# A change to a kernel

A Trainium2 kernel in raw Bass. Each change is traced through the code before it is run; then its result is given, and at the end why.

## The inputs

From the reference program:

~~~python
kernel_name = 'mk_gnn_resnorm_d4_gnn_r64_fa9f28'
~~~

The reference program's inputs, by name, type and shape:

~~~text
x: float32 [100000, 64]
src: int32 [50000]
dst: int32 [50000]
L1_gnn_W_lin: float32 [64, 64]
L1_gnn_b_lin: float32 [64]
L1_gnn_W_rot: float32 [64, 64]
L1_gnn_b_rot: float32 [64]
L2_gnn_W1: float32 [128, 64]
L2_gnn_b1: float32 [64]
L2_gnn_W2: float32 [128, 64]
L2_gnn_b2: float32 [64]
L2_gnn_W3: float32 [128, 64]
L2_gnn_b3: float32 [64]
L3_gnn_W_pool: float32 [3, 64, 64]
L3_gnn_b_pool: float32 [3, 64]
L3_gnn_W_self: float32 [3, 64, 64]
L3_gnn_W_neigh: float32 [3, 64, 64]
L3_gnn_bias: float32 [3, 64]
~~~

## The kernel

This version passes the check below. Parts that the changes do not touch are left out, as marked.

~~~python
import concourse.bass as bass
from concourse import mybir
from contextlib import ExitStack
P = 128
D = 64
NODES, EDGES = 100000, 50000
PAIRS = 49
GROUPS = 2 * PAIRS
ET, NT = 4, 8
EG, NG = ET * P, NT * P
EDGES_PAD = GROUPS * EG
NODES_PAD = GROUPS * NG
SPARES = EG
COLS = GROUPS * ET
COLS_BUF = COLS + 2 * ET
HI = NODES_PAD // P
HALF = HI // 2
HT = HI // 7
INFO = 4
XW = D + INFO
EPS = 1e-5
FAR = -3.0e38
CREDIT = 2
F32, I32, U32, BF16, F16 = (mybir.dt.float32, mybir.dt.int32, mybir.dt.uint32, mybir.dt.bfloat16, mybir.dt.float16)
ALU, ACT, AX = mybir.AluOpType, mybir.ActivationFunctionType, mybir.AxisListType
class Phase:
# ... lines 27 to 33 stand in the diff
        self.side = side
        self.msg = msg
        self.agg = agg
        self.keep = keep
        self.w, self.bias = w, bias
        self.self_rows, self.resid, self.after, self.out = self_rows, resid, after, out
# ... lines 40 to 45 stand in the diff
    def after(self, ph, g):
        return self.sem, CREDIT + self.at[ph] * self.each + g + 1
class Arrivals:
    def __init__(self, sems, phases, each=1, primed=False):
        self.sems, self.at, self.each, self.primed = sems, {p: n for n, p in enumerate(phases)}, each, primed
    def after(self, ph, i, b):
        return self.sems[b], 16 * self.each * (self.at[ph] * PAIRS + i + 1) + 16 * self.primed
    def before(self, ph, i, b):
        return self.sems[b], 16 * self.each * (self.at[ph] * PAIRS + i) + 16 * self.primed
    def all(self, ph):
        return [self.after(ph, PAIRS - 1, b) for b in range(2)]
def wait(eng, *pairs):
    for sem, value in pairs:
        eng.wait_ge(sem, value)
def settle(eng, pace):
    eng.sem_inc(pace, 1)
def paced(eng, pace, *pairs):
    for pair in pairs:
        wait(eng, pair)
        settle(eng, pace)
def run_skewed(eng, steps):
# ... lines 67 to 76 left out
    for g in range(2 * pairs, GROUPS):
        for ahead, do in steps:
            if g + ahead < GROUPS:
                do(*divmod(g + ahead, 2))
def graph_kernel(nc, x, src_e, dst_e, next_e, src_tiles, dst_rows, prev_rows, w_lin, b_lin, w_rot, b_rot,
                 w1, b1, w2, b2, w3, b3, w_pool, b_pool, w_self, w_neigh, bias, out):
    ctx = ExitStack()
# ... lines 84 to 97 stand in the diff
    side_of = {"same": same_d, "far": far_d}
    def edge_rows(name):
        t = table[name]
        if name in STATES:
            t = t[NODES_PAD:NODES_PAD + EDGES_PAD, :]
        return t.rearrange("(g p j) d -> g p (j d)", p=P, j=ET)
    def node_rows(name):
        t = {"x": x, "out": out}.get(name)
# ... lines 106 to 112 stand in the diff
              node_after="ln", node_out="T2"),
        Phase("l1", fwd="T1", fwd_idx="src_own", side="same", agg=(ALU.mult, ALU.add), w="l1", self_rows="T1",
              bias="l1", after="ln", out="T2", nodes=True, node_self="T2", node_w="w1a", node_bias="b1",
              node_after="relu", node_out="H1"),
        Phase("l2a", fwd="T2", fwd_idx="src_own", scale="inv_out", side="same", agg=(ALU.mult, ALU.add), w="w1",
              self_rows="T2", bias="b1", after="relu", out="H1"),
        Phase("sum1", rev="H1", rev_scale="inv_in", rev_sum="S1"),
        Phase("l2b", fwd="S1", fwd_idx="dst", agg="pass", w="w2", self_rows="H1", bias="b2", after="relu", out="H2",
              nodes=True, node_self="H1", node_q="S1", node_w="w2", node_bias="b2", node_after="relu", node_out="H2"),
        Phase("sum2", fwd="H2", fwd_idx="src_own", scale="inv_all", side="same", agg=(ALU.mult, ALU.add), keep="F3",
              rev="H2", rev_scale="inv_all_dst", rev_sum="S2"),
        Phase("l2c", fwd="S2", fwd_idx="dst", side="F3", agg="add", w="w3", self_rows="H2", resid="T2", bias="b3",
              after="ln", out="T3", nodes=True, node_self="H2", node_q="S2", node_w="w3", node_bias="b3",
              node_resid="T2", node_after="ln", node_out="T3"),
    ]
    for n, (before, name) in enumerate((("T3", "G1"), ("G1", "G2"), ("G2", "FA"))):
        last = n == 2
        PHASES.append(Phase(
            "l3" + "abc"[n], fwd=before, fwd_idx="src_own", side="same", msg=n, agg=(ALU.mult, ALU.max), w=f"conv{n}",
            self_rows=before, resid="T3" if last else None, bias=f"bias{n}", after="ln" if last else "relu", out=name,
            nodes=True, node_self=before, node_w=f"self{n}", node_bias=f"bias{n}", node_resid="T3" if last else None,
            node_after="ln" if last else "relu", node_out="out" if last else name))
    PHASES.append(Phase("scatter", scatter=True))
    def which(test):
        return [p.name for p in PHASES if test(p)]
    with ctx:
        def sb(name, shape, dt=F32):
            return ctx.enter_context(nc.sbuf_tensor(name, shape, dt))
        def sem(name):
            return ctx.enter_context(nc.semaphore(name))
# ... lines 143 to 146 left out
        idx_all = {n: sb(f"idx_{n}", [P, COLS_BUF], U32) for n in ("dst", "src", "src_own", "dst_own", "sum", "out")}
        src_f = sb("src_f", [P, COLS_BUF])
        info_src = sb("info_src", [P, GROUPS, ET, INFO])
        info_dst = sb("info_dst", [P, GROUPS, ET, INFO])
        inv_in = sb("inv_in", [P, GROUPS, ET])
        spare = sb("spare", [P, ET])
        before = sb("before", [P, EG])
        eps = sb("eps", [P, 1])
        zero = sb("zero", [P, 1024])
# ... lines 156 to 162 left out
        stacked = {n: sb(f"stack_{n}", [P, D]) for n in [*STACKS, "centre"]}
        pair = {n: sb(f"pair_{n}", [P, P]) for n in [*PAIRED, "centre"]}
# ... lines 165 to 171 left out
        two = range(2)
        ib = [sb(f"ib{b}", [P, ET], U32) for b in two]
        ib2 = [sb(f"ib2{b}", [P, ET], U32) for b in two]
        ib3 = [sb(f"ib3{b}", [P, ET], U32) for b in two]
        got = [sb(f"got{b}", [P, ET, XW]) for b in two]
        stack = [sb(f"stack{b}", [P, ET, 2 * D]) for b in two]
# ... lines 178 to 188 left out
        res = [sb(f"res{b}", [P, ET, D]) for b in two]
        nrows = [sb(f"nrows{b}", [P, NT, D]) for b in two]
        wide_n = sb("wide_n", [P, 4 * NT * P])
        nstack = [wide_n[:, b * NT * P:(b + 1) * NT * P].rearrange("p (j d) -> p j d", j=NT) for b in two]
        nresid = [sb(f"nresid{b}", [P, NT, D]) for b in two]
        nt = [wide_n[:, (2 + b) * NT * P:(3 + b) * NT * P] for b in two]
# ... lines 195 to 201 stand in the diff
        rev_ph = which(lambda p: p.rev)
        scat_ph = which(lambda p: p.scatter)
        agg_ph = which(lambda p: p.agg)
        edge_ph = which(lambda p: p.w)
        out_ph = which(lambda p: p.out)
        node_ph = which(lambda p: p.nodes)
        msg_ph = which(lambda p: p.msg is not None)
        ln_ph = which(lambda p: p.after in ("ln", "norm_ln"))
        nln_ph = which(lambda p: p.node_after == "ln")
        steps = {}
# ... lines 212 to 223 stand in the diff
                ("biased", which(lambda p: p.bias)), ("nbiased", which(lambda p: p.node_bias)),
                ("resid_added", which(lambda p: p.resid)), ("nresid_added", which(lambda p: p.node_resid)),
                ("var_ready", ln_ph), ("nvar_ready", nln_ph), ("var2_ready", ["l0"]),
                ("rstd_ready", ln_ph), ("nrstd_ready", nln_ph), ("rstd2_ready", ["l0"]),
                ("res_ready", out_ph), ("nres_ready", node_ph)):
            steps[name] = Step(sem(name), phases, 2 if name in ("idx_ready", "idx2_ready") else 0)
        s = steps
        def pairof(name):
            return [sem(f"{name}{b}") for b in two]
# ... lines 233 to 241 left out
        rows_in = Arrivals(pairof("rows_in"), which(lambda p: p.self_rows))
        resid_in = Arrivals(pairof("resid_in"), which(lambda p: p.resid or p.scatter))
        nrows_in = Arrivals(pairof("nrows_in"), node_ph)
        nq_in = Arrivals(pairof("nq_in"), which(lambda p: p.node_q))
        nresid_in = Arrivals(pairof("nresid_in"), which(lambda p: p.node_resid))
        stored = Arrivals(pairof("stored"), which(lambda p: p.out or p.keep), primed=True)
        nstored = Arrivals(pairof("nstored"), node_ph, primed=True)
        added = sem("added")
# ... lines 250 to 268 stand in the diff
        hot_hi = [[sb(f"hot_hi{k}{b}", [P, HI], BF16) for b in two] for k in two]
        count_up = sb("count_up", [P, HI], F16)
        count_i = sb("count_i", [P, HI], I32)
        node_i = sb("node_i", [P, HI], I32)
        edge_i = [sb(f"edge_i{k}", [P, COLS], I32) for k in range(3)]
# ... lines 274 to 279 stand in the diff
        info_t = wide_n[0:HT, 0:7 * P * INFO].rearrange("h (k l f) -> h k l f", k=7, f=INFO)
        xh = [sb(f"xh{b}", [P, NT, XW]) for b in two]
        xh_info = [sb(f"xh_info{b}", [P, NT * INFO]) for b in two]
        drow = sb("drow", [GROUPS, EG], I32)
        prow = sb("prow", [GROUPS, EG], I32)
        same = sb("same", [GROUPS, EG])
# ... lines 286 to 291 left out
        links, sp_pace, pool_pace, pe_pace = sem("links"), sem("sp_pace"), sem("pool_pace"), sem("pe_pace")
# ... lines 293 to 299 left out
        def _(sp):
            for name in steps:
                sp.sem_inc(steps[name].sem, CREDIT)
            for k, a in enumerate((src_e, dst_e, next_e)):
                sp.dma_start(edge_i[k][:, :], a).then_inc(prep_in, 16)
# ... lines 305 to 312 left out
                    sp.dma_start(pair[name][D * k:D * (k + 1), D * k:D * (k + 1)], w).then_inc(consts_in, 16)
            for n in range(3):
                sp.dma_start(pool_w[n][:, :], w_pool[n]).then_inc(consts_in, 16)
# ... lines 316 to 326 stand in the diff
            paced(sp, sp_pace, (masks_ready, 1))
            sp.dma_start(same_d, same[:, :]).then_inc(masks_out, 16)
            sp.dma_start(far_d, far[:, :]).then_inc(masks_out, 16)
            paced(sp, sp_pace, (info_ready, 7))
# ... lines 331 to 363 stand in the diff
                    if p.side:
                        paced(sp, sp_pace, s["agg_ready"].after(ph, g - 2))
                        a = F3[g] if p.side == "F3" else side_of[p.side][bass.ds(g, 1), :].to_broadcast([D, EG])
                        sp.dma_start(side[b][:, :], a).then_inc(side_in.sems[b], 16)
                    if p.resid:
                        paced(sp, sp_pace, s["resid_added"].after(ph, g - 2))
                        sp.dma_start(resid[b][:, :, :].rearrange("p j d -> p (j d)"),
                                     edge_rows(p.resid)[g]).then_inc(resid_in.sems[b], 16)
                    if p.node_resid:
                        paced(sp, sp_pace, s["nresid_added"].after(ph, g - 2))
                        sp.dma_start(nresid[b][:, :, :].rearrange("p j d -> p (j d)"),
                                     node_rows(p.node_resid)[g]).then_inc(nresid_in.sems[b], 16)
                def load_rows(i, b, p=p, ph=ph):
                    g = 2 * i + b
                    if p.self_rows:
                        paced(sp, sp_pace, s["turned"].after(ph, g - 2))
                        sp.dma_start(stack[b][:, :, D:2 * D], edge_rows(p.self_rows)[g].rearrange(
# ... lines 381 to 386 stand in the diff
                            sp.dma_start(nstack[b][:, :, 0:D], node_rows(p.node_q)[g].rearrange(
                                "p (j d) -> p j d", d=D)).then_inc(nq_in.sems[b], 16)
                        else:
# ... lines 390 to 395 stand in the diff
                    if p.out:
                        paced(sp, sp_pace, s["res_ready"].after(ph, g))
                        sp.dma_start(edge_rows(p.out)[g], res[b][:, :, :].rearrange("p j d -> p (j d)")).then_inc(
                            stored.sems[b], 16)
                    if p.nodes:
                        paced(sp, sp_pace, s["nres_ready"].after(ph, g))
                        sp.dma_start(node_rows(p.node_out)[g],
                                     nres[b][:, :, :].rearrange("p j d -> p (j d)")).then_inc(nstored.sems[b], 16)
                def load_res(i, b, ph=ph):
                    if not isinstance(i, int) or i > 0:
                        paced(sp, sp_pace, scattered.before(ph, i, b))
                    sp.dma_start(res[b][:, :, :].rearrange("p j d -> p (j d)"),
                                 edge_rows("FA")[2 * i + b]).then_inc(resid_in.sems[b], 16)
# ... lines 409 to 418 left out
        def _(pool):
# ... lines 420 to 433 left out
            nc.gpsimd.affine_select(out=before[:, 3 * P:EG], in_=ones[:, :], compare_op=ALU.is_gt, fill=0.0, base=0,
                                    pattern=[[-1, P]], channel_multiplier=1)
            nc.gpsimd.iota(count_i[:, :], pattern=[[1, HI]], base=0, channel_multiplier=0)
# ... lines 437 to 442 stand in the diff
                def gather(i, b, p=p, ph=ph):
                    g = 2 * i + b
                    if p.fwd:
                        wait(pool, s["idx_ready"].after(ph, g))
                        if ph in s["got_used"].at:
                            wait(pool, s["got_used"].after(ph, g - 2))
                        else:
                            wait(pool, s["turned"].after(ph, g - 2))
# ... lines 451 to 457 stand in the diff
                            pool.indirect_dma_start(
                                to, None, table[p.fwd],
                                bass.IndirectOffsetOnAxis(ib[b][:, j:j + 1], 0)).then_inc(gathered(ph).sems[b], 16)
                        if p.rev:
                            pool.indirect_dma_start(
                                got2[b][:, j, :], None, table[p.rev],
                                bass.IndirectOffsetOnAxis(ib2[b][:, j:j + 1], 0)).then_inc(gathered_rev.sems[b], 16)
                def put(i, b, p=p, ph=ph):
                    g = 2 * i + b
                    if p.rev:
                        wait(pool, s["summed_ready"].after(ph, g), s["idx3_ready"].after(ph, g))
                        pool.wait_ge(added, 16 * (COLS * rev_ph.index(ph) + ET * g) + 16)
# ... lines 470 to 474 left out
                if p.scatter:
                    def scatter(i, b, ph=ph):
# ... lines 477 to 479 left out
                        for j in range(ET):
                            pool.indirect_dma_start(
                                out, bass.IndirectOffsetOnAxis(ib[b][:, j:j + 1], 0),
                                res[b][:, j, :], None, bounds_check=NODES_PAD - 1,
                                oob_is_err=False).then_inc(scattered.sems[b], 16)
# ... lines 485 to 501 left out
        def _(pe):
            T = nc.tensor
            pe.wait_ge(pool_built, 2)
            wait(pe, (dve_chain, 1))
# ... lines 506 to 508 left out
            T.matmul(bank[4][:, 0:P], hot_lo[0][0][:, :], hot_lo[0][0][:, :], start=True,
                     stop=True).then_inc(hot_used, 2)
            with pe.Fori(0, COLS // 2) as i:
                for b in two:
                    pe.wait_ge(hot_ready, 2 * i + b + 1)
# ... lines 514 to 518 left out
                    last.then_inc(hot_used, 1)
            pe.wait_ge(hot_ready, COLS + 1)
# ... lines 521 to 532 left out
            for k in range(7):
                if k >= 2:
                    pe.wait_ge(info_ready, k - 1)
                for f in range(INFO):
                    last = T.transpose(bank[k % 2][0:HT, f * P:(f + 1) * P], field[f][:, k * HT:(k + 1) * HT], eye[:, :])
                last.then_inc(pe_chain, 1)
            pe.wait_ge(consts_in, 16 * N_CONSTS)
            for n, p in enumerate(PHASES):
                ph = p.name
                def turn(i, b, p=p, ph=ph):
                    g = 2 * i + b
                    if p.agg:
                        wait(pe, s["got_used"].after(ph, g) if p.scale else gathered(ph).after(ph, i, b))
                        if p.self_rows:
                            wait(pe, rows_in.after(ph, i, b))
                        wait(pe, s["got_t_ready"].after(ph, g - 2))
                        if ph in s["own_t_ready"].at:
                            wait(pe, s["own_t_ready"].after(ph, g - 2))
                        settle(pe, pe_pace)
                        width = 2 * D if p.self_rows else D
# ... lines 553 to 555 left out
                def turn_nodes(i, b, p=p, ph=ph):
                    g = 2 * i + b
                    if p.nodes:
                        wait(pe, nrows_in.after(ph, i, b), s["nt_ready"].after(ph, g - 1))
# ... lines 560 to 567 left out
                def combine(i, b, p=p, ph=ph):
                    g = 2 * i + b
                    if p.w:
                        if p.agg == "pass":
                            wait(pe, s["got_t_ready"].after(ph, g))
                        else:
                            wait(pe, s["agg_ready"].after(ph, g), s["own_t_ready"].after(ph, g))
                        wait(pe, s["biased" if p.bias else "res_ready"].after(ph, g - 2))
# ... lines 576 to 581 left out
                def combine_nodes(i, b, p=p, ph=ph):
                    g = 2 * i + b
                    if p.nodes:
                        wait(pe, s["nt_ready"].after(ph, g), s["nbiased" if p.node_bias else "nres_ready"].after(ph, g - (2 if ph == "own" else 1)))
# ... lines 586 to 590 left out
                        else:
                            for j in range(NT // 2):
                                cols = slice(j * P, (j + 1) * P)
# ... lines 594 to 596 left out
                def message(i, b, p=p, ph=ph):
                    g = 2 * i + b
                    if p.msg is not None:
                        wait(pe, s["got_t_ready"].after(ph, g), s["msg_ready"].after(ph, g - 1))
# ... lines 601 to 615 left out
        def _(act):
            A = nc.scalar
# ... lines 618 to 622 left out
            act.wait_ge(dve_chain, 2)
            act.wait_ge(pool_built, 2)
            A.activation(tmp[:, :], field[0][:, :], ACT.Sqrt).then_inc(act_chain, 1)
            act.wait_ge(dve_chain, 3)
            A.copy(eps[0:1, :], eps[0:1, :]).then_inc(act_chain, 1)
            for k in range(7):
                act.wait_ge(pe_chain, 3 + k)
                A.copy(info_t[:, k, :, :].rearrange("h l f -> h f l"),
                       bank[k % 2][0:HT, :].rearrange("h (f l) -> h f l", f=INFO)).then_inc(info_ready, 1)
            for n, p in enumerate(PHASES):
                ph = p.name
                def evacuate(i, b, p=p, ph=ph):
                    g = 2 * i + b
                    if p.agg:
# ... lines 637 to 640 left out
                        A.copy(to.rearrange("c (q j) -> c j q", j=ET),
                               bank[b][0:P if whole else D, :].rearrange("c (j q) -> c j q", j=ET)).then_inc(
                                   s["got_t_ready"].sem, 1)
                def evacuate_own(i, b, p=p, ph=ph):
                    g = 2 * i + b
                    if ph in s["own_t_ready"].at:
                        wait(act, s["turned"].after(ph, g), s["out_summed"].after(ph, g - 2))
                        A.copy(key[b][D:P, :].rearrange("c (q j) -> c j q", j=ET),
                               bank[b][D:P, :].rearrange("c (j q) -> c j q", j=ET)).then_inc(
                                   s["own_t_ready"].sem, 1)
                def evacuate_nodes(i, b, p=p, ph=ph):
                    g = 2 * i + b
                    if p.nodes:
                        wait(act, s["nturned"].after(ph, g), s["nout_summed"].after(ph, g - 2))
# ... lines 655 to 660 stand in the diff
                        wait(act, s["msg_summed"].after(ph, g), s["agg_ready"].after(ph, g - 2))
                        A.activation(msg_t[b][:, :], bank[2][0:D, :], ACT.Relu,
                                     bias=b_pool_col[:, p.msg:p.msg + 1]).then_inc(s["msg_ready"].sem, 1)
                    if p.rev:
                        wait(act, s["deduped"].after(ph, g))
                        if not isinstance(i, int) or i > 0:
                            act.wait_ge(added, 16 * (COLS * rev_ph.index(ph) + ET * (g - 1)) + 16)
                        A.copy(summed[b][:, :, :].rearrange("p j d -> p (j d)"),
                               bank[2][:, 0:ET * D]).then_inc(s["summed_ready"].sem, 1)
                def squares(i, b, p=p, ph=ph):
                    g = 2 * i + b
                    if p.w:
                        if p.after == "relu":
                            wait(act, s["biased"].after(ph, g))
                            A.activation(res[b][:, :, :], res[b][:, :, :], ACT.Relu).then_inc(s["res_ready"].sem, 1)
                        else:
# ... lines 677 to 679 left out
                            wait(act, s["out_summed" if p.after == "norm_ln" else "resid_added" if p.resid
                                      else "biased"].after(ph, g), s["var_ready"].after(ph, g - 2))
                            A.activation(sq[b][:, :, :], a, ACT.Square).then_inc(s["squared"].sem, 1)
                def squares_nodes(i, b, p=p, ph=ph):
                    g = 2 * i + b
                    if p.nodes:
                        if p.node_after == "relu":
                            wait(act, s["nbiased"].after(ph, g))
                            A.activation(nres[b][:, :, :], nres[b][:, :, :], ACT.Relu).then_inc(s["nres_ready"].sem, 1)
                        else:
# ... lines 690 to 692 left out
                            wait(act, s["nout_summed" if not p.node_bias else "nresid_added" if p.node_resid
                                      else "nbiased"].after(ph, g), s["nvar_ready"].after(ph, g - 2))
                            A.activation(nsq[b][:, :, :], a, ACT.Square).then_inc(s["nsquared"].sem, 1)
                def roots(i, b, p=p, ph=ph):
                    g = 2 * i + b
                    if ph in s["std_ready"].at:
                        v = "var2" if p.after == "norm_ln" else "var"
                        wait(act, s[v + "_ready"].after(ph, g), s["rstd_ready"].after(ph, g - 1))
                        A.activation(stat["std"][:, :], stat[v][:, :], ACT.Sqrt, bias=eps[:, 0:1],
                                     scale=1.0 / D).then_inc(s["std_ready"].sem, 1)
                def roots_nodes(i, b, p=p, ph=ph):
                    g = 2 * i + b
                    if ph in s["nstd_ready"].at:
                        wait(act, s["nvar_ready"].after(ph, g), s["nrstd_ready"].after(ph, g - 1))
                        A.activation(nstat["std"][:, :], nstat["var"][:, :], ACT.Sqrt, bias=eps[:, 0:1],
# ... lines 708 to 714 stand in the diff
            link_count = [0]
            def link(ins):
                link_count[0] += 1
                ins.then_inc(links, 1)
                dve.wait_ge(links, link_count[0])
            V.memset(hot_lo[0][0][:, :], 0.0)
            for name in idx_all:
                V.memset(idx_all[name][:, COLS:COLS_BUF], 0)
            V.memset(hot_hi[0][0][:, :], 0.0).then_inc(dve_chain, 1)
            wait(dve, (prep_in, 16 * 5), (pool_built, 2))
            link(V.tensor_copy(count_up[:, :], count_i[:, :]))
            for k in two:
                link(V.tensor_scalar(shifted[:, :], edge_i[k][:, :], P - 1, None, ALU.bitwise_and))
# ... lines 728 to 747 stand in the diff
            link(V.tensor_scalar(dst_f[:, :], dst_f[:, :], float(NODES_PAD), None, ALU.subtract))
            link(V.tensor_tensor(dst_f[:, :], dst_f[:, :], last_f[:, :], ALU.mult))
            link(V.tensor_scalar(idx_all["out"][:, 0:COLS], dst_f[:, :], float(NODES_PAD), None, ALU.add))
            link(V.tensor_copy(spare[:, :], part_i[:, :]))
            link(V.tensor_tensor(same[:, :], drow[:, :], prow[:, :], ALU.is_equal))
            V.tensor_scalar(far[:, :], same[:, :], 1.0, -FAR, ALU.subtract, ALU.mult).then_inc(masks_ready, 1)
            dve.wait_ge(act_chain, 1)
            V.tensor_scalar(field[0][:, :], deg[1][:, :], 1.0, None, ALU.max).then_inc(dve_chain, 1)
# ... lines 756 to 761 left out
            for h in two:
                cols = slice(h * HALF, (h + 1) * HALF)
# ... lines 764 to 766 left out
            for h in two:
                cols = slice(h * HALF, (h + 1) * HALF)
# ... lines 769 to 776 left out
            V.reciprocal(field[0][:, :], tmp[:, :]).then_inc(dve_chain, 1)
# ... lines 778 to 781 left out
                link(V.tensor_copy(stacked["centre"][half, :], eye[half, half]))
                link(V.tensor_copy(pair["centre"][half, half], eye[half, half]))
            link(V.tensor_tensor(stacked["l1"][D:P, :], stacked["l1"][D:P, :], eye[D:P, D:P], ALU.add))
            link(V.tensor_tensor(pair["rot"][:, :], pair["rot"][:, :], eye[:, :], ALU.add))
            for w, halves in ((stacked["centre"], 1), (stacked["l1"], 1), (stacked["w3"], 1), (stacked["conv2"], 1),
                              (pair["centre"], 2), (pair["rot"], 2), (pair["self2"], 2), (brow["l1"], 1),
                              (brow["b3"], 1), (brow["bias2"], 1)):
                a = w[:, :].rearrange("p (k d) -> p k d", d=D)
                m = row_mean[:, 0:halves]
# ... lines 791 to 801 stand in the diff
                ph = p.name
                def fetch_idx(g, b, p=p, ph=ph):
                    cols = bass.ds(g * ET, ET)
                    if p.fwd or p.scatter:
                        V.tensor_copy(ib[b][:, :], idx_all["out" if p.scatter else p.fwd_idx][:, cols]).then_inc(
                            s["idx_ready"].sem, 1)
                    if p.rev:
                        V.tensor_copy(ib2[b][:, :], idx_all["dst_own"][:, cols]).then_inc(s["idx2_ready"].sem, 1)
                def receive(i, b, p=p, ph=ph):
# ... lines 811 to 815 left out
                    if p.fwd:
                        wait(dve, gathered(ph).after(ph, i, b))
                    if p.rev:
# ... lines 819 to 842 stand in the diff
                                        ALU.mult).then_inc(s["got2_used"].sem, 1)
                        wait(dve, srow_in.after(ph, i, b))
                        for k in range(ET):
                            last = V.tensor_scalar(equal[b][:, k, 0:(k + 1) * P], src_row[b][:, 0:(k + 1) * P],
                                                   src_f[:, bass.ds(g * ET + k, 1)], None, ALU.is_equal)
                        last.then_inc(s["equal_ready"].sem, 1)
                        if not isinstance(i, int) or i > 0:
                            dve.wait_ge(added, 16 * (COLS * rev_ph.index(ph) + ET * (g - 1)) + 16)
                        V.tensor_copy(ib3[b][:, :], idx_all["sum"][:, cols]).then_inc(s["idx3_ready"].sem, 1)
                def rank(i, b, p=p, ph=ph):
                    g = 2 * i + b
                    cols = bass.ds(g * ET, ET)
                    wait(dve, srow_in.after(ph, i, b))
                    for k in range(ET):
                        last = V.scalar_tensor_tensor(
# ... lines 858 to 861 left out
                    V.tensor_tensor(dup[:, 1, :], spare[:, :], src_f[:, cols], ALU.subtract).then_inc(
# ... lines 863 to 868 left out
                    V.tensor_tensor(dup[:, 2, :], dup[:, 0, :], dup[:, 1, :], ALU.mult).then_inc(s["dup_off"].sem, 1)
                    wait(dve, s["dup_off"].after(ph, g))
                    V.tensor_tensor(idx_all["sum"][:, cols], dup[:, 2, :], src_f[:, cols], ALU.add)
                def add_up(i, b, p=p, ph=ph):
                    g = 2 * i + b
                    if p.bias:
                        wait(dve, s["out_summed"].after(ph, g), stored.before(ph, i, b))
# ... lines 876 to 882 left out
                def add_up_nodes(i, b, p=p, ph=ph):
                    g = 2 * i + b
                    if p.node_bias:
                        wait(dve, s["nout_summed"].after(ph, g), nstored.before(ph, i, b))
# ... lines 887 to 893 left out
                def variance(i, b, p=p, ph=ph):
                    g = 2 * i + b
                    if ph in s["squared"].at:
# ... lines 897 to 899 left out
                        if p.after == "norm_ln":
                            wait(dve, s["var_ready"].after(ph, g))
                            V.tensor_tensor(stat["var2"][:, :], stat["var"][:, :], inv_in[:, g, :],
                                            ALU.mult).then_inc(s["var2_ready"].sem, 1)
# ... lines 904 to 909 left out
                def normalise(i, b, p=p, ph=ph):
                    g = 2 * i + b
                    if ph in s["std_ready"].at:
                        wait(dve, s["std_ready"].after(ph, g))
                        V.reciprocal(stat["rstd"][:, :], stat["std"][:, :]).then_inc(s["rstd_ready"].sem, 1)
                        wait(dve, s["rstd_ready"].after(ph, g))
                        a, r = res[b][:, :, :], stat["rstd"]
                        if p.after == "norm_ln":
                            V.tensor_tensor(stat["rstd2"][:, :], stat["rstd"][:, :], info_dst[:, g, :, 0],
                                            ALU.mult).then_inc(s["rstd2_ready"].sem, 1)
                            wait(dve, s["rstd2_ready"].after(ph, g), stored.before(ph, i, b))
                            a, r = bank[3 + b][:, 0:ET * D].rearrange("p (j d) -> p j d", d=D), stat["rstd2"]
                        V.tensor_tensor(res[b][:, :, :], a, bc(r[:, :], ET), ALU.mult).then_inc(
                            s["res_ready"].sem, 1)
                def normalise_nodes(i, b, p=p, ph=ph):
                    g = 2 * i + b
                    if ph in s["nstd_ready"].at:
                        wait(dve, s["nstd_ready"].after(ph, g))
                        V.reciprocal(nstat["rstd"][:, :], nstat["std"][:, :]).then_inc(s["nrstd_ready"].sem, 1)
# ... lines 929 to 935 left out
                def scan(i, b, p=p, ph=ph):
                    g = 2 * i + b
                    if ph in s["agg_ready"].at:
# ... lines 939 to 946 left out
                        if p.agg == "add":
                            last = V.tensor_tensor(key[b][0:D, :], got_t[b][:, :], side[b][:, :], ALU.add)
# ... lines 949 to 967 left out
def kernel(x, src, dst, L1_gnn_W_lin, L1_gnn_b_lin, L1_gnn_W_rot, L1_gnn_b_rot, L2_gnn_W1, L2_gnn_b1, L2_gnn_W2,
# ... lines 969 to 976 left out
    src, dst = np.asarray(src), np.asarray(dst)
# ... lines 978 to 1004 left out
~~~

## The check

Each version is built for the chip and then run in the instruction-level simulator with its race detector on. The run must end, and the outputs must be finite and agree with the reference within bounds. A version can fail by a data race, a semaphore race, a deadlock, NaN or inf, wrong values, a read of memory that it has not written, or a refusal by the build. The simulator fills memory that was never written with NaN and refuses most reads of bytes that still belong to an earlier tile.

## Change 1, to the kernel above

~~~diff
--- before.py
+++ after.py
@@ -27,7 +27,7 @@
     def __init__(self, name, fwd=None, fwd_idx=None, scale=None, rev=None, rev_scale=None, rev_sum=None, side=None,
                  msg=None, agg=None, keep=None, w=None, bias=None, self_rows=None, resid=None,
                  after=None, out=None, nodes=False, node_self=None, node_q=None, node_w=None,
-                 node_bias=None, node_resid=None, node_after=None, node_out=None, scatter=False):
+                 node_bias=None, node_resid=None, node_after=None, node_out=None, scatter=False, build=None):
         self.name = name
         self.fwd, self.fwd_idx, self.scale = fwd, fwd_idx, scale
         self.rev, self.rev_scale, self.rev_sum = rev, rev_scale, rev_sum
@@ -40,6 +40,7 @@
         self.nodes, self.node_self, self.node_q, self.node_w = nodes, node_self, node_q, node_w
         self.node_bias, self.node_resid, self.node_after, self.node_out = node_bias, node_resid, node_after, node_out
         self.scatter = scatter
+        self.build = build
 class Step:
     def __init__(self, sem, phases, more=0):
         self.sem, self.each, self.at = sem, GROUPS + more, {p: n for n, p in enumerate(phases)}
@@ -84,14 +85,15 @@
     def dram(name, shape, dt=F32):
         return nc.dram_tensor(name, shape, dt).ap()
     STATES = ["T1", "T2", "H1", "H2", "T3", "G1", "G2"]
+    info_d = dram("info_d", [NODES_PAD, INFO])
     table = {n: dram(n, [NODES_PAD + EDGES_PAD, D]) for n in STATES}
     table["XH"] = dram("XH", [NODES_PAD, XW])
+    table["info"] = info_d
     table["XA"] = dram("XA", [EDGES_PAD, D])
     table["FA"] = dram("FA", [EDGES_PAD, D])
     table["S1"] = dram("S1", [NODES_PAD + SPARES, D])
     table["S2"] = dram("S2", [NODES_PAD + SPARES, D])
     F3 = dram("F3", [GROUPS, D, EG])
-    info_d = dram("info_d", [NODES_PAD, INFO])
     same_d = dram("same_d", [GROUPS, EG])
     far_d = dram("far_d", [GROUPS, EG])
     prime_d = dram("prime_d", [16, 16])
@@ -106,7 +108,7 @@
         t = table[name][0:NODES_PAD, :] if t is None else t
         return t.rearrange("(g p j) d -> g p (j d)", p=P, j=NT)
     PHASES = [
-        Phase("own", fwd="XH", fwd_idx="dst", after="root", out="XA", nodes=True, node_self="x", node_w="centre",
+        Phase("own", fwd="info", fwd_idx="dst", build="XH", nodes=True, node_self="x", node_w="centre",
               node_after="ln", node_out="T1"),
         Phase("l0", fwd="XH", fwd_idx="src", scale="norm", side="far", agg=(ALU.add, ALU.max), w="centre",
               self_rows="XA", after="norm_ln", out="T1", nodes=True, node_self="T1", node_w="rot", node_bias="l1",
@@ -195,7 +197,6 @@
         nres = [sb(f"nres{b}", [P, NT, D]) for b in two]
         sq = [sb(f"sq{b}", [P, ET, D]) for b in two]
         nsq = [sb(f"nsq{b}", [P, NT, D]) for b in two]
-        factor = [sb(f"factor{b}", [P, ET]) for b in two]
         stat = {k: sb(f"stat_{k}", [P, ET]) for k in ("var", "var2", "std", "rstd", "rstd2")}
         nstat = {k: sb(f"nstat_{k}", [P, NT]) for k in ("var", "std", "rstd")}
         fwd_ph = which(lambda p: p.fwd)
@@ -212,12 +213,12 @@
         every = [p.name for p in PHASES]
         for name, phases in (
                 ("idx_ready", fwd_ph + scat_ph), ("idx2_ready", rev_ph), ("idx3_ready", rev_ph),
-                ("got_used", which(lambda p: p.scale or p.fwd == "XH")), ("root_ready", ["own"]),
+                ("got_used", which(lambda p: p.scale or p.build)), ("xh_info_put", ["own"]),
                 ("got2_used", rev_ph), ("equal_ready", which(lambda p: p.rev or p.name == "l2a")), ("dup_found", ["l2a"]),
                 ("spare_off", ["l2a"]), ("dup_off", ["l2a"]),
                 ("turned", agg_ph), ("nturned", node_ph), ("msg_summed", msg_ph), ("deduped", rev_ph),
                 ("out_summed", edge_ph), ("nout_summed", node_ph),
-                ("got_t_ready", agg_ph), ("own_t_ready", which(lambda p: p.w and p.agg != "pass")),
+                ("xh_rows_put", ["own"]), ("got_t_ready", agg_ph), ("own_t_ready", which(lambda p: p.w and p.agg != "pass")),
                 ("nt_ready", node_ph), ("msg_ready", msg_ph), ("summed_ready", rev_ph),
                 ("squared", ln_ph), ("nsquared", nln_ph), ("std_ready", ln_ph), ("nstd_ready", nln_ph),
                 ("agg_ready", which(lambda p: p.agg and p.agg != "pass")),
@@ -250,19 +251,24 @@
         consts_in, zeroed, prep_in = sem("consts_in"), sem("zeroed"), sem("prep_in")
         pool_built, dve_chain, act_chain, pe_chain = sem("pool_built"), sem("dve_chain"), sem("act_chain"), sem("pe_chain")
         hot_ready, hot_used = sem("hot_ready"), sem("hot_used")
-        info_out, xh_in, xh_ready, xh_out = sem("info_out"), pairof("xh_in"), sem("xh_ready"), pairof("xh_out")
+        info_out = sem("info_out")
+        xh_in = Arrivals(pairof("xh_in"), ["own"])
+        xh_out = Arrivals(pairof("xh_out"), ["own"], primed=True)
+        xa_idx, xa_in, xa_out = sem("xa_idx"), pairof("xa_in"), pairof("xa_out")
         masks_out, masks_ready, info_ready = sem("masks_out"), sem("masks_ready"), sem("info_ready")
         def nbank(p, b):
             return bank[3 + b] if p.name == "own" else bank[7]
         def barrier(eng, n):
             if n == 0:
-                wait(eng, (xh_out[0], 16 * PAIRS), (xh_out[1], 16 * PAIRS), (masks_out, 32), (zeroed, 32 * (GROUPS + 1)))
+                wait(eng, (info_out, 16 * 7), (masks_out, 32), (zeroed, 32 * (GROUPS + 1)))
                 return
             before = PHASES[n - 1]
             if before.name in stored.at:
                 wait(eng, *stored.all(before.name))
             if before.nodes:
                 wait(eng, *nstored.all(before.name))
+            if before.build:
+                wait(eng, *xh_out.all(before.name), (xa_out[0], 16 * PAIRS), (xa_out[1], 16 * PAIRS))
             if before.rev:
                 wait(eng, (added, 16 * COLS * (rev_ph.index(before.name) + 1) + 16))
         hot_lo = [[sb(f"hot_lo{k}{b}", [P, P], BF16) for b in two] for k in two]
@@ -274,6 +280,7 @@
         part_i = sb("part_i", [P, ET], I32)
         lo_f = [sb(f"lo_f{k}", [P, COLS]) for k in two]
         hi_f = [sb(f"hi_f{k}", [P, COLS]) for k in two]
+        root = lo_f[0][:, :].rearrange("p (g j) -> p g j", j=ET)
         deg = [sb(f"deg{k}", [P, HI]) for k in two]
         field = [wide[:, k * HI:(k + 1) * HI] for k in range(INFO)]
         tmp = sb("tmp", [P, HI])
@@ -316,11 +323,16 @@
             for name, v in B_ROWS.items():
                 sp.dma_start(brow[name][:, :], v.to_broadcast([P, D])).then_inc(consts_in, 16)
             sp.dma_start(b_pool_col[:, :], b_pool).then_inc(consts_in, 16)
-            for n, sm in enumerate(stored.sems + nstored.sems):
+            for n, sm in enumerate(stored.sems + nstored.sems + xh_out.sems):
                 sp.dma_start(prime_d[n:n + 1, :], zero[0:1, 0:16]).then_inc(sm, 16)
-            with sp.Fori(0, GROUPS) as g:
-                for name in ("S1", "S2"):
-                    sp.dma_start(node_rows(name)[g], zero[:, 0:NT * D]).then_inc(zeroed, 16)
+            with sp.Fori(0, PAIRS) as i:
+                for b in two:
+                    g = 2 * i + b
+                    for name in ("S1", "S2"):
+                        sp.dma_start(node_rows(name)[g], zero[:, 0:NT * D]).then_inc(zeroed, 16)
+                    paced(sp, sp_pace, (xa_in[b], 16 * ET * (i + 1)))
+                    sp.dma_start(edge_rows("XA")[g], res[b][:, :, :].rearrange("p j d -> p (j d)")).then_inc(
+                        xa_out[b], 16)
             for name in ("S1", "S2"):
                 sp.dma_start(table[name][NODES_PAD:, :].rearrange("(p j) d -> p (j d)", p=P),
                              zero[:, 0:ET * D]).then_inc(zeroed, 16)
@@ -331,33 +343,15 @@
             info_rows = info_d.rearrange("(k h l) f -> k h (l f)", k=7, l=P)
             for k in range(7):
                 sp.dma_start(info_rows[k], info_t[:, k, :, :].rearrange("h l f -> h (l f)")).then_inc(info_out, 16)
-            paced(sp, sp_pace, (info_out, 16 * 7))
-            x_rows, xh_rows = node_rows("x"), node_rows("XH")
             info_in = info_d.rearrange("(g p j) f -> g p (j f)", p=P, j=NT)
-            def load_xh(i, b):
-                g = 2 * i + b
-                if not isinstance(i, int) or i > 0:
-                    paced(sp, sp_pace, (xh_out[b], 16 * i))
-                sp.dma_start(xh[b][:, :, 0:D], x_rows[g].rearrange("p (j d) -> p j d", d=D)).then_inc(xh_in[b], 16)
-                sp.dma_start(xh_info[b][:, :], info_in[g]).then_inc(xh_in[b], 16)
-            def store_xh(i, b):
-                g = 2 * i + b
-                paced(sp, sp_pace, (xh_ready, g + 1))
-                sp.dma_start(xh_rows[g], xh[b][:, :, :].rearrange("p j w -> p (j w)")).then_inc(xh_out[b], 16)
-            load_xh(0, 0)
-            load_xh(0, 1)
-            store_xh(0, 0)
-            with sp.Fori(1, PAIRS) as i:
-                load_xh(i, 0)
-                store_xh(i - 1, 1)
-                load_xh(i, 1)
-                store_xh(i, 0)
-            store_xh(PAIRS - 1, 1)
             for n, p in enumerate(PHASES):
                 ph = p.name
                 barrier(sp, n)
                 def load_beside(i, b, p=p, ph=ph):
                     g = 2 * i + b
+                    if p.build:
+                        paced(sp, sp_pace, s["xh_info_put"].after(ph, g - 2))
+                        sp.dma_start(xh_info[b][:, :], info_in[g]).then_inc(xh_in.sems[b], 16)
                     if p.rev or ph == "l2a":
                         paced(sp, sp_pace, s["equal_ready"].after(ph, g - 2))
                         sp.dma_start(src_row[b][:, :], src_tiles[g].to_broadcast([P, EG])).then_inc(srow_in.sems[b], 16)
@@ -381,6 +375,8 @@
                             "p (j d) -> p j d", d=D)).then_inc(rows_in.sems[b], 16)
                     if p.nodes:
                         paced(sp, sp_pace, s["nturned"].after(ph, g - 2))
+                        if p.build:
+                            paced(sp, sp_pace, s["xh_rows_put"].after(ph, g - 2))
                         a = node_rows(p.node_self)[g].rearrange("p (j d) -> p j d", d=D)
                         if p.node_q:
                             sp.dma_start(nstack[b][:, :, D:2 * D], a).then_inc(nrows_in.sems[b], 16)
@@ -390,6 +386,10 @@
                             sp.dma_start(nrows[b][:, :, :], a).then_inc(nrows_in.sems[b], 16)
                 def store(i, b, p=p, ph=ph):
                     g = 2 * i + b
+                    if p.build:
+                        paced(sp, sp_pace, s["xh_rows_put"].after(ph, g), s["xh_info_put"].after(ph, g))
+                        sp.dma_start(node_rows(p.build)[g], xh[b][:, :, :].rearrange("p j w -> p (j w)")).then_inc(
+                            xh_out.sems[b], 16)
                     if p.keep:
                         paced(sp, sp_pace, s["agg_ready"].after(ph, g))
                         sp.dma_start(F3[g], key[b][0:D, :]).then_inc(stored.sems[b], 16)
@@ -437,6 +437,20 @@
             nc.gpsimd.iota(node_i[:, :], pattern=[[P, HI]], base=0, channel_multiplier=1)
             nc.gpsimd.iota(part_i[:, :], pattern=[[P, ET]], base=NODES_PAD, channel_multiplier=1).then_inc(pool_built, 1)
             pool.dma_start(prime_d[8:9, :], zero[0:1, 0:16]).then_inc(added, 16)
+            def gather_x(i, b):
+                g = 2 * i + b
+                wait(pool, (xa_idx, g + 1))
+                if not isinstance(i, int):
+                    wait(pool, (xa_out[b], 16 * i))
+                settle(pool, pool_pace)
+                for j in range(ET):
+                    pool.indirect_dma_start(res[b][:, j, :], None, x,
+                                            bass.IndirectOffsetOnAxis(ib[b][:, j:j + 1], 0)).then_inc(xa_in[b], 16)
+            for b in two:
+                gather_x(0, b)
+            with pool.Fori(1, PAIRS) as i:
+                for b in two:
+                    gather_x(i, b)
             for n, p in enumerate(PHASES):
                 ph = p.name
                 barrier(pool, n)
@@ -451,7 +465,7 @@
                     if p.rev:
                         wait(pool, s["idx2_ready"].after(ph, g), s["got2_used"].after(ph, g - 2))
                     settle(pool, pool_pace)
-                    width = XW if p.fwd == "XH" else D
+                    width = {"XH": XW, "info": INFO}.get(p.fwd, D)
                     for j in range(ET):
                         if p.fwd:
                             to = got[b][:, j, 0:width] if ph in s["got_used"].at else stack[b][:, j, 0:D]
@@ -655,6 +669,10 @@
                         for k in range(2 if p.node_q else 1):
                             last = A.copy(nt[b][:, k * 512:(k + 1) * 512], bank[5 + k][:, :])
                         last.then_inc(s["nt_ready"].sem, 1)
+                def put_rows(i, b, p=p, ph=ph):
+                    if p.build:
+                        wait(act, nrows_in.after(ph, i, b), xh_out.before(ph, i, b))
+                        A.copy(xh[b][:, :, 0:D], nrows[b][:, :, :]).then_inc(s["xh_rows_put"].sem, 1)
                 def message(i, b, p=p, ph=ph):
                     g = 2 * i + b
                     if p.msg is not None:
@@ -708,7 +726,7 @@
                                      scale=1.0 / D).then_inc(s["nstd_ready"].sem, 1)
                 if not p.scatter:
                     run_skewed(act, ((1, message), (0, squares), (0, squares_nodes), (0, roots), (2, evacuate),
-                                     (2, evacuate_own), (0, roots_nodes), (2, evacuate_nodes)))
+                                     (2, evacuate_own), (0, roots_nodes), (2, evacuate_nodes), (1, put_rows)))
         @block.vector
         def _(dve):
             V = nc.vector
@@ -728,20 +746,26 @@
                 link(V.tensor_copy(lo_f[k][:, :], shifted[:, :]))
                 link(V.tensor_scalar(shifted[:, :], edge_i[k][:, :], 7, None, ALU.arith_shift_right))
                 link(V.tensor_copy(hi_f[k][:, :], shifted[:, :]))
-            with dve.Fori(0, COLS // 2) as i:
+            link(V.tensor_copy(idx_all["dst"][:, 0:COLS], edge_i[1][:, :]))
+            for b in two:
+                V.tensor_copy(ib[b][:, :], idx_all["dst"][:, b * ET:(b + 1) * ET]).then_inc(xa_idx, 1)
+            with dve.Fori(0, PAIRS) as i:
                 for b in two:
-                    c = 2 * i + b
-                    dve.wait_ge(hot_used, c + 1)
-                    for k in two:
-                        V.tensor_scalar(hot_lo[k][b][:, :], count_up[:, 0:P], lo_f[k][:, bass.ds(c, 1)], None,
-                                        ALU.is_equal)
-                        last = V.tensor_scalar(hot_hi[k][b][:, :], count_up[:, :], hi_f[k][:, bass.ds(c, 1)], None,
-                                               ALU.is_equal)
-                    last.then_inc(hot_ready, 1)
+                    g = 2 * i + b
+                    for j in range(ET):
+                        c = g * ET + j
+                        dve.wait_ge(hot_used, c + 1)
+                        for k in two:
+                            V.tensor_scalar(hot_lo[k][j % 2][:, :], count_up[:, 0:P], lo_f[k][:, bass.ds(c, 1)], None,
+                                            ALU.is_equal)
+                            last = V.tensor_scalar(hot_hi[k][j % 2][:, :], count_up[:, :], hi_f[k][:, bass.ds(c, 1)],
+                                                   None, ALU.is_equal)
+                        last.then_inc(hot_ready, 1)
+                    dve.wait_ge(xa_in[b], 16 * ET * (i + 1))
+                    V.tensor_copy(ib[b][:, :], idx_all["dst"][:, bass.ds((g + 2) * ET, ET)]).then_inc(xa_idx, 1)
             dve.wait_ge(hot_used, COLS + 2)
             V.memset(hot_lo[0][0][:, :], 0.0).then_inc(hot_ready, 1)
             link(V.tensor_copy(idx_all["src"][:, 0:COLS], edge_i[0][:, :]))
-            link(V.tensor_copy(idx_all["dst"][:, 0:COLS], edge_i[1][:, :]))
             link(V.tensor_copy(src_f[:, 0:COLS], edge_i[0][:, :]))
             link(V.tensor_copy(dst_f[:, :], edge_i[1][:, :]))
             link(V.tensor_tensor(last_f[:, :], edge_i[1][:, :], edge_i[2][:, :], ALU.not_equal))
@@ -791,11 +815,6 @@
                 link(V.tensor_reduce(m, a, AX.X, ALU.add))
                 link(V.tensor_scalar(m, m, -1.0 / D, None, ALU.mult))
                 link(V.tensor_tensor(a, a, m.unsqueeze(2).to_broadcast([P, halves, D]), ALU.add))
-            with dve.Fori(0, PAIRS) as i:
-                for b in two:
-                    dve.wait_ge(xh_in[b], 32 * (i + 1))
-                    V.tensor_copy(xh[b][:, :, D:XW],
-                                  xh_info[b][:, :].rearrange("p (j f) -> p j f", f=INFO)).then_inc(xh_ready, 1)
             def bc(ap, n):
                 return ap.unsqueeze(2).to_broadcast([P, n, D])
             for n, p in enumerate(PHASES):
@@ -819,24 +838,29 @@
                         wait(dve, gathered_rev.after(ph, i, b))
                     fetch_idx(g + 2, b)
                     cols = bass.ds(g * ET, ET)
-                    if ph == "own":
-                        V.reciprocal(factor[b][:, :], got[b][:, :, D]).then_inc(s["root_ready"].sem, 1)
-                        wait(dve, s["root_ready"].after(ph, g), stored.before(ph, i, b))
-                        V.tensor_tensor(res[b][:, :, :], got[b][:, :, 0:D], bc(factor[b][:, :], ET),
-                                        ALU.mult).then_inc(s["res_ready"].sem, 1)
+                    if p.build:
+                        wait(dve, xh_in.after(ph, i, b), xh_out.before(ph, i, b))
+                        V.tensor_copy(xh[b][:, :, D:XW], xh_info[b][:, :].rearrange(
+                            "p (j f) -> p j f", f=INFO)).then_inc(s["xh_info_put"].sem, 1)
+                        V.tensor_copy(info_dst[:, g, :, :], got[b][:, :, 0:INFO])
+                        V.tensor_copy(idx_all["dst_own"][:, cols], got[b][:, :, INFO - 1])
+                        V.reciprocal(root[:, g, :], got[b][:, :, 0])
+                        V.tensor_tensor(inv_in[:, g, :], got[b][:, :, 0], got[b][:, :, 0], ALU.mult).then_inc(
+                            s["got_used"].sem, 1)
                     if p.scale:
                         wait(dve, s["turned"].after(ph, g - 2))
+                        if p.after == "norm_ln":
+                            wait(dve, rows_in.after(ph, i, b))
+                            V.tensor_tensor(stack[b][:, :, D:2 * D], stack[b][:, :, D:2 * D], bc(root[:, g, :], ET),
+                                            ALU.mult)
                         f = bc(got[b][:, :, D], ET) if p.scale == "norm" else scale_of(p, p.scale, g)
                         last = V.tensor_tensor(stack[b][:, :, 0:D], got[b][:, :, 0:D], f, ALU.mult)
                         if p.fwd != "XH":
                             last.then_inc(s["got_used"].sem, 1)
                     if p.fwd == "XH":
-                        k = ph == "own"
-                        V.tensor_copy((info_dst if k else info_src)[:, g, :, :], got[b][:, :, D:XW])
-                        last = V.tensor_copy(idx_all["dst_own" if k else "src_own"][:, cols], got[b][:, :, XW - 1])
-                        if k:
-                            last = V.tensor_tensor(inv_in[:, g, :], got[b][:, :, D], got[b][:, :, D], ALU.mult)
-                        last.then_inc(s["got_used"].sem, 1)
+                        V.tensor_copy(info_src[:, g, :, :], got[b][:, :, D:XW])
+                        V.tensor_copy(idx_all["src_own"][:, cols], got[b][:, :, XW - 1]).then_inc(
+                            s["got_used"].sem, 1)
                     if p.rev:
                         wait(dve, s["deduped"].after(ph, g - 2))
                         V.tensor_tensor(scaled2[b][:, :, :], got2[b][:, :, :], scale_of(p, p.rev_scale, g),
~~~

### Trace

1. The diff in order.
- `Phase` gains `build`.
- `info_d` moves up and becomes `table["info"]`.
- Phase "own" gathers `info` rather than `XH`, drops `after`/`out` and builds `XH`.
- `factor` goes.
- `got_used` covers scale or build phases; `root_ready` gives way to `xh_info_put` and `xh_rows_put`.
- `xh_in` and `xh_out` become Arrivals (the latter primed); `xa_idx`, `xa_in`, `xa_out` are new.
- Barrier 0 waits for `info_out`; barrier 1 adds `xh_out` and `xa_out`.
- `root` views `lo_f[0]`.
- SP: six primes, `XA` stores inside the zero loop, old XH loop removed, `xh_info` loads and XH stores inside "own".
- Pool: `gather_x` loops; gather width 4 for `info`.
- ACT: `put_rows` at lead 1.
- DVE: `dst` indices early, `ib` refills in the one-hot loop, old xh loop removed, `receive` rewritten.

2. `xa_idx` and `ib`. Two copies of `ib[b]` bring `xa_idx` to 2. Pool `gather_x(0, 0)` waits 1 and `gather_x(0, 1)` waits 2. In DVE trip i=0, b=0, after columns 0 to 3, `dve.wait_ge(xa_in[b], 16 * ET * (i + 1))` needs 64, so four gathers have landed before `ib[0]` is overwritten with columns 8 to 11, and `xa_idx` becomes 3, which is what g=2 awaits. Middle trip g=50: it waits 51, given by the refill at g=48. At the last, g=97, the refill reads columns 396 to 399; `COLS_BUF` is 392+8=400, and that tail was memset to 0. The final count is 100. Each refill follows its reader.

3. `res[b]` in the prelude. For i=1 Pool waits `xa_out[b]` at 16, after SP's store 0. SP's store i waits `xa_in[b]` at 64*(i+1). Could gather i+1 help fill that count? It starts only after `xa_out` 16*(i+1), hence after the store. Exact counts, and one buffer owner at a time. Barrier 1 asks 16*49 on each `xa_out`, matching 49 stores.

4. Does the prelude form a cycle? SP store waits on Pool, Pool on DVE's `xa_idx`, DVE on PE's `hot_used`, PE on `hot_ready`. The constant loads printed are issued by SP before the zero loop, and the PE counting loop asks only for one-hots. With `hot_used` starting at 2, c=0 waits 1 and c=391 waits 392. `j % 2` equals c mod 2 since `ET`=4, so PE's buffers agree. `zeroed` gets 98*2*16+32 = 32*99, the barrier value. No cycle.

5. `idx_all["dst"]` is copied from `edge_i[1]` with `link` before its first reader. `x` must have `NODES_PAD` rows because `node_rows("x")` cuts it into 98 groups; the old gather used the same indices on `XH`, also `NODES_PAD` rows. In bounds.

6. Are `info` rows written before gathering? `info_out` reaches 112 after seven stores, and Pool and SP both pass barrier 0. `info_t` lies in `wide_n`, shared with `nt`. ACT first writes `nt` after `nturned`, which follows `nrows_in`, loaded by SP after barrier 0. Ordered.

7. `root` reuses `lo_f[0]`: 392 columns = 98*4. Its printed readers end with the counting loop on the same engine. It is written in "own" ahead of the `got_used` increment, and read in l0 a whole phase later, behind gathers that waited on `got_used`. The Trainium skill warns that adjacent Vector instructions need care for read-after-write; here no adjacent pair depends. The four reads of `got` precede `got_used`.

8. Values. `got[..., 0]` is field 0, the reciprocal of a root. `reciprocal` restores the root; the old code stored `x[dst]` times that into `XA`, the new one stores `x[dst]` and multiplies in l0. Same product.

9. l0's in-place scaling of `stack[b][:, :, D:2 * D]`: DVE waits `turned(g-2)` and `rows_in(g)`. PE's `turn` waits `got_used(g)`, incremented by a later DVE instruction; that queue is strict FIFO per the skill. SP's next load waits `turned(g-2)`. Ordered both ways. l0's later writes of `res` follow `rows_in`, itself after SP's barrier on `xa_out`.

10. `xh` in "own". ACT writes columns 0:64, DVE 64:68. Both wait `xh_out.before`: 16 for i=0 from the prime, 32 for i=1. SP stores after `xh_rows_put` and `xh_info_put`. `nrows` reload waits both `nturned(g-2)` and `xh_rows_put(g-2)`. `xh_info` reload waits `xh_info_put(g-2)`. The last trip asks 16*48+16, met by store 48 of that parity. No race here. Primes use rows 0 to 5, and `added` uses row 8.

11. Could the new waits lock? DVE `receive(g)` now waits for the XH store of g-2, which on SP follows store(g-3)'s `nres_ready(g-3)`. The old own branch waited `stored.before`, from the same place in `store`, so DVE's lead there could not exceed 2. `put_rows(G)` runs at ACT step G-1, earlier than the `squares_nodes(G)` that store(G) already needed.

12. `rows_in(G+2)` in l0: in l2c, store(G) needs ACT `roots_nodes(G)`, which follows `evacuate(G+2)`, hence `load_rows(G+2)` already preceded that store. So `receive(G+2)` finds its rows. `load_beside(G+2)` and its exact lead stand in left-out lines of SP's skew; the same is true of `load_rows` being late enough for `xh_rows_put`. With lead 2 for loads, `xh_rows_put(G)` needs ACT through step G-1 and store(G-2), both earlier. A lead of 3 could block, but nothing printed shows it.

13. Removed waits: `xh_out` at barrier 0 moves to barrier 1, before l0 gathers `XH`. Removing "own" from `stored` is uniform because `at` is rebuilt from the phase list. SBUF shrinks by `factor`. `x` and `info` are legal gather sources; ACT and DVE touch only SBUF in the new copies.

14. Forecast: no certain fault found. The riskiest new access is the `nrows` to `xh` copy with its SP and DVE waits, closed by `xh_out.before` and the `xh_rows_put(g-2)` wait; the residual doubt is a deadlock from the unprinted SP lead.

Verdict before the run: it passes the check (chance of passing: 77 in 100).

### Result

The version failed with a data race.

~~~text
RaceCondition: Single-core race (core 0)
READ(pair_centre) without proper synchronization with prior op WRITE(pair_centre) which is DVE instruction #1738, but this READ is only synchronized with DVE instructions through #1716.
Prior Instruction I-6145 : DVE TensorTensor wait:S[links]>=57 out=[dt.float32@pair_centre_set:[[128, 128], [1, 128]]] in=[dt.float32@pair_centre_set:[[128, 128], [1, 128]], dt.float32@row_mean_set:[[2, 128], [1, 2], [0, 64]]] op=AluOpType.add  update:S[links]++1
Current Instruction I-3101 :  PE Matmult out=[dt.float32@bank3_set:[[512, 128], [1, 128]]] in=[dt.float32@pair_centre_set:[[128, 128], [1, 128]], dt.float32@wide_n_set+2048:[[4096, 128], [1, 128]]] start_tensor_calc=True stop_tensor_calc=True tile_size=(128, 128) tile_position=(0, 0) 
  F
~~~

## Trying a fix

The message says that PE's `Matmult` into `bank3_set` reads `pair_centre` while ordered only behind DVE #1716. The unordered write is DVE #1738, I-6145, the in-place `ALU.add` of `row_mean` that centres the weights. In "own", `combine_nodes` waits for `nt_ready`, which leads through ACT and `nrows_in` to SP's barrier 0. That barrier formerly needed `xh_out`, hence `xh_ready`, which DVE raised only after the centring loop. The change replaced it by `info_out`, 16 * 7, which needs no weight preparation. PE must wait for a DVE increment after the whole loop. The first `fetch_idx` of "own" supplies it: `idx_ready` at CREDIT + 1 = 3. One wait before PE's phase loop also covers the other `stacked` and `pair` weights. The message's tail is cut.

~~~diff
--- before.py
+++ after.py
@@ -552,4 +552,5 @@
                 last.then_inc(pe_chain, 1)
             pe.wait_ge(consts_in, 16 * N_CONSTS)
+            wait(pe, s["idx_ready"].after("own", 0))
             for n, p in enumerate(PHASES):
                 ph = p.name
~~~

Each centring write is followed by DVE's wait on `links`, so `idx_ready` at 3 orders all of them before PE's phase matmuls. Pool already waits for the same count, and later increments come from DVE in order. PE has finished its counting and info transposes by then, so DVE's preparation should not depend on anything behind the new wait. Left-out lines, the SP lead and races hidden behind this first report remain the risk. Chance of passing: 77 in 100.

The patched version passed the check.

The run confirms that the wait for `idx_ready` closes the reported race and does not lock; the patched version was not run on a chip. It cures the fault and keeps all of change 1. It gives up one overlap: standing before the phase loop, the wait also holds back `turn_nodes` of "own", which reads no centred weight. The wait could stand in `combine_nodes` instead, ahead of the first matmul with `pair["centre"]`; that placement was not run.

## Why change 1 failed

The deciding rule comes from the message: a read on one engine needs a synchronisation path from the last write on another. The printed waits on `links` are DVE's own, so they order nothing for PE. Before the change, PE inherited that order through SP's `store_xh`, barrier 0 and `nrows_in`.

A chip could be harmed: its engines run unsynchronised, and PE could multiply by uncentred weights (not run).

The trace in hindsight. Step 13 fell short: "Removed waits: `xh_out` at barrier 0 moves to barrier 1, before l0 gathers `XH`." The sentence holds for the `XH` bytes, but the step stopped there and took it that nothing else relied on that wait at barrier 0. Step 1 listed "old xh loop removed" for DVE, yet no step asked what preceded that loop on the queue.

The printed code showed it: the centring loop stands directly above the removed `xh_ready` increments, and "own" uses `node_w="centre"`. For g=0, the `nres_ready` wait in `combine_nodes` is met by the credit alone, and `consts_in` proves only that the DMA arrived.

Step 9 was not at fault: the patched version keeps the in-place scaling and its waits unchanged. Step 14 was wrong to call the `nrows` to `xh` copy the riskiest access and to leave only a deadlock as doubt: the fault lay in a read of `pair["centre"]` that no step traced. The deadlock doubt did not materialise: the patched version keeps those waits and its run ended.

To carry over. When a change removes a producer loop and its barrier, list every earlier write on that engine which the barrier also published to other engines. Then check that the waits of the first remaining reader lead back to an increment on the last such write or on a later compute instruction of that engine, or to one made behind a wait or an explicit drain that covers that write. A wait that the credit alone meets gives no order behind the step that the wait names.
